# A change to a kernel

A Trainium2 kernel in raw Bass. Each change is traced through the code before it is run; then its result is given, and at the end why.

## The inputs

From the reference program:

~~~python
kernel_name = 'mk_adaln_d1_jaxref_r2_8bb737'
~~~

The reference program's inputs, by name, type and shape:

~~~text
L0_attn_x: float32 [8, 1024, 512]
L0_attn_time_decay: float32 [512]
L0_attn_time_first: float32 [512]
L0_attn_time_mix_key: float32 [1, 1, 512]
L0_attn_time_mix_value: float32 [1, 1, 512]
L0_attn_time_mix_receptance: float32 [1, 1, 512]
L0_attn_Wk: float32 [512, 512]
L0_attn_Wv: float32 [512, 512]
L0_attn_Wr: float32 [512, 512]
L0_attn_Wo: float32 [512, 512]
L0_attn_bo: float32 [512]
L0_ffn_w_gate: float32 [1408, 512]
L0_ffn_w_up: float32 [1408, 512]
L0_ffn_w_down: float32 [512, 1408]
L0_c: float32 [8, 512]
L0_wmod: float32 [512, 3072]
~~~

## The kernel

This version passes the check below. Parts that the changes do not touch are left out, as marked.

~~~python
import numpy as np
import concourse.bass as bass
from concourse import mybir
from contextlib import ExitStack
B, S, H, I = 8, 1024, 512, 1408
P = 128
BLOCK = 16
TILES = B * S // P
SEQ = S // P
KC = H // P
IC = I // P
CH = 2 * P
HALF = I // 2
NB, NBH = H // BLOCK, HALF // BLOCK
PIECE = HALF // 2
MODS = 6
EPS = 1e-5
SX, SW = 16.0, 256.0
SQ = 32.0
TIE = 1.0 + 2.0 ** -21
TINY = 1e-12
C0 = float(round(1.1 * 2 ** 22))
CS_ROOT = float(np.float32(np.sqrt(0.19 * 2 ** 22)))
FIRST, LOOPED = 2, 7
def rwkv_swiglu_kernel(nc, x, time_decay, time_first, share_k, share_v, share_r, wk, wv, wr, wo, bo,
                       w_gate, w_up, w_down, c, wmod, out, mod_dram):
    nc.disable_value_cache = True
    F32, F16, BF16 = mybir.dt.float32, mybir.dt.float16, mybir.dt.bfloat16
    ALU = mybir.AluOpType
    ACT = mybir.ActivationFunctionType
    AX = mybir.AxisListType
    xt = x.rearrange("b (t p) h -> (b t p) h", p=P)
    ot = out.rearrange("b (t p) h -> (b t p) h", p=P)
    ctx = ExitStack()
    with ctx:
        def sb(name, shape, dt):
            return ctx.enter_context(nc.sbuf_tensor(name, shape, dt))
        def sem(name):
            return ctx.enter_context(nc.semaphore(name))
        w_gu = sb("w_gu", [P, KC, 2, 2, I], F16)
        w_dn = sb("w_dn", [P, 2, IC, H], F16)
        w_pr = sb("w_pr", [P, 4, 2, KC, H], F16)
        tab = sb("tab", [P, 5, H], F32)
        a_mod = sb("a_mod", [P, 2, KC, B], F32)
# ... lines 45 to 49 left out
        id32 = sb("id32", [P, P], F32)
        id16 = sb("id16", [P, P], F16)
        mhalf = sb("mhalf", [P, 1], F32)
        zcol = sb("zcol", [P, 3 * KC], F32)
        xa = sb("xa", [P, 2, H], F32)
        st1 = sb("st1", [P, 16], F32)
        mixed = sb("mixed", [P, 3 * (2 * KC * 3 * P + 2 * KC * P)], F16)
        kin = mixed[:, 0:3 * 2 * KC * 3 * P].rearrange("p (m a k n) -> p m a k n", m=3, a=2, k=KC)
        now = mixed[:, 3 * 2 * KC * 3 * P:].bitcast(F32).rearrange("p (m k n) -> p m k n", m=3, k=KC)
        last_xT = mixed[:, 0:2 * KC * P].rearrange("p (a k n) -> p a k n", a=2, k=KC)
        before = sb("before", [P, 3, KC, P + 1], F32)
        ek = sb("ek", [P, 2, CH], F32)
        ekv = sb("ekv", [P, 2, CH], F32)
        th = sb("th", [P, 2, CH], F32)
        num = sb("num", [P, 2, CH + 1], F32)
        den = sb("den", [P, 2, CH + 1], F32)
        carry = sb("carry", [P, 2, KC], F32)
        rw = sb("rw", [P, 2, 2, KC, CH], F16)
        x2 = sb("x2", [P, 4, H], F32)
        st2 = sb("st2", [P, 16], F32)
        hx = sb("hx", [P, H], F32)
        hxl = sb("hxl", [P, 2, H], F16)
        xT = sb("xT", [P, 2, KC, P], F16)
        tq = sb("tq", [P, HALF], F32)
        fin = sb("fin", [P, H], F32)
        sq = sb("sq", [P, HALF], BF16)
        sqx = sb("sqx", [P, H], BF16)
        nq = sb("nq", [P, HALF], F16)
        sg = sb("sg", [P, 2, PIECE], F32)
        h2 = sb("h2", [P, 2, HALF], F32)
        h2l = sb("h2l", [P, 2, 2, HALF], F16)
        h2T = sb("h2T", [P, 2, IC, P], F16)
        amax = sb("amax", [P, 3, NBH], F32)
        inv = sb("inv", [P, 3, NBH], F32)
        sneg = sb("sneg", [P, 3, NBH], F32)
        shi = sb("shi", [P, 3, NBH], BF16)
        slo = sb("slo", [P, 3, NBH], F16)
        bank = [ctx.enter_context(nc.psum_tensor(f"bank{i}", [P, 512], F32)) for i in range(8)]
        bank16 = [b[:, :].bitcast(F16) for b in bank]
        ps_k, ps_v, ps_r, ps_o, ps_t = bank[4], bank[5], bank[0], bank[6], bank[7]
        ps_inv = [ps_t[:, n * NBH:(n + 1) * NBH] for n in range(3)]
        c_in, mix_in, small_in = sem("c_in"), sem("mix_in"), sem("small_in")
        wmod_in = [sem(f"wmod_in{n}") for n in range(2)]
# ... lines 93 to 101 left out
        wd_in = [sem(f"wd_in{n}") for n in range(2)]
        wd_s, wd_v, wd_p, wd_t = (sem(n) for n in ("wd_s", "wd_v", "wd_p", "wd_t"))
        wd_c = sem("wd_c")
        xa_in = [sem(f"xa_in{n}") for n in range(2)]
        xr_in = [sem(f"xr_in{n}") for n in range(4)]
        tab_in = sem("tab_in")
        gb_in = sem("gb_in")
        stored = [sem(f"stored{n}") for n in range(4)]
        ln1_v, ln1_p, ln1_s, ln1_t = (sem(n) for n in ("ln1_v", "ln1_p", "ln1_s", "ln1_t"))
        hT_s = sem("hT_s")
        mix_v = sem("mix_v")
        kinh_s, kinl_p = sem("kinh_s"), sem("kinl_p")
        kvr_t = sem("kvr_t")
        exp_s = sem("exp_s")
        cin_p, cout_p = sem("cin_p"), sem("cout_p")
        wkv_v = sem("wkv_v")
        rwh_s, rwl_p = sem("rwh_s"), sem("rwl_p")
        o_t, o_v, o_p, o_s = sem("o_t"), sem("o_v"), sem("o_p"), sem("o_s")
        bias_p = sem("bias_p")
        aff_p = sem("aff_p")
        xq_v, xq_s, xq_p = sem("xq_v"), sem("xq_s"), sem("xq_p")
        xt_in = sem("xt_in")
        gu_t, sg_s = sem("gu_t"), sem("sg_s")
        h2_v = sem("h2_v")
        hq_v, hq_s, hq_p = sem("hq_v"), sem("hq_s"), sem("hq_p")
        ht_in = [sem(f"ht_in{n}") for n in range(2)]
        dn_t, fin_v, fin_p = sem("dn_t"), sem("fin_v"), sem("fin_p")
        PER = {ln1_v: 2, ln1_p: 3, ln1_s: 1, ln1_t: 1, hT_s: 25, mix_v: 1, kinh_s: 3, kinl_p: 3,
               kvr_t: 3, exp_s: 2, cin_p: 2, cout_p: 2, wkv_v: 12, rwh_s: 1, rwl_p: 1,
               o_t: 1, o_v: 4, o_p: 3, o_s: 1, aff_p: 2, bias_p: 1, xq_v: 8, xq_s: 1, xq_p: 3, xt_in: 16,
               gu_t: 4, sg_s: 4, h2_v: 4, hq_v: 16, hq_s: 2, hq_p: 6, ht_in[0]: 32, ht_in[1]: 32, dn_t: 1, fin_v: 1, fin_p: 1}
        def apart(eng):
            eng.wait_ge(const_p, 1)
        def reg(eng, value):
            if not isinstance(value, int):
                value = eng.to_reg(value)
                apart(eng)
            return value
        def nth(eng, s, turn, k=None):
            t, j = turn
            per = PER[s]
            value = t * (SEQ * per) + (j * per + (per if k is None else k))
            return reg(eng, value) if eng in (nc.gpsimd, nc.sync) else value
        def came(eng, turn, places):
            t, j = turn
            value = t * (SEQ // places * 16) + (j // places + 1) * 16
            return reg(eng, value) if eng in (nc.gpsimd, nc.sync) else value
        def past(turn):
            return not isinstance(turn[0], int) or turn[1] >= 0
        def count(s, turn, k):
            return turn[0] * (SEQ * PER[s]) + (turn[1] * PER[s] + k)
        def at_seq(seq):
            return slice(seq, seq + 1) if isinstance(seq, int) else bass.ds(seq, 1)
        def tile_of(tiles, turn):
            return tiles[rows_of(turn), :]
        def rows_of(turn):
            t, j = turn
            return slice(j * P, (j + 1) * P) if isinstance(t, int) else bass.ds(t * (SEQ * P) + j * P, P)
        def mod_of(seq):
            return mod_dram[at_seq(seq)]
        def both(ps):
            return ps[:, :].rearrange("p (u n) -> p u n", u=2)
        def transpose_h2(s, part):
            rows = h2l[:, :, :, :].rearrange("p a h n -> p a (h n)")
            for n in range(8 * part, min(8 * part + 8, 2 * IC)):
                at, k, a = (n % 8) * P, n // 2, n % 2
                last = nc.tensor.transpose(bank16[1 + part][:, at:at + P], rows[:, a, k * P:(k + 1) * P], id16[:, :])
            last.then_inc(s, 1)
        def runs(turn):
            t, j = turn
            return not isinstance(t, int) or 0 <= j < TILES
        def fills(turn):
            return -5 <= turn[1] < KC - 5
        def ends(turn):
            return TILES - 4 <= turn[1] < TILES
        def apart_row(turn):
            return ends(later(turn, -1)) and turn[1] % 2 == 1
        def row_place(turn):
            return last_xT if apart_row(turn) else xT
        def later(turn, n):
            return turn[0], turn[1] + n
        def ln1_load(sp, n):
            if past(later(n, -2)):
                sp.wait_ge(ln1_t, nth(sp, ln1_t, later(n, -2)))
            sp.dma_start(xa[:, n[1] % 2, :], tile_of(xt, n)).then_inc(xa_in[n[1] % 2], 16)
        def ln1_stats(dve, n):
            dve.wait_ge(xa_in[n[1] % 2], came(dve, n, 2))
            if past(later(n, -1)):
                dve.wait_ge(ln1_p, nth(dve, ln1_p, later(n, -1)))
            nc.vector.bn_stats(st1[:, 0:6], xa[:, n[1] % 2, :]).then_inc(ln1_v, 1)
            aggregate(dve, st1, ln1_v, count(ln1_v, n, 1))
        def ln1_factors(pool, n):
            pool.wait_ge(ln1_v, nth(pool, ln1_v, n))
            if past(later(n, -1)):
                pool.wait_ge(ln1_s, nth(pool, ln1_s, later(n, -1)))
            norm_factors(pool, st1, ln1_p, lambda k: count(ln1_p, n, k))
        def ln1_normal(act, n):
            act.wait_ge(ln1_p, nth(act, ln1_p, n))
            nc.scalar.activation(xa[:, n[1] % 2, :], xa[:, n[1] % 2, :], ACT.Identity, scale=st1[:, 9:10],
                                 bias=st1[:, 11:12]).then_inc(ln1_s, 1)
        def ln1_transpose(pe, n):
            pe.wait_ge(ln1_s, nth(pe, ln1_s, n))
            if past(later(n, -1)):
                pe.wait_ge(hT_s, nth(pe, hT_s, later(n, -1)))
            for k in range(KC):
                last = nc.tensor.transpose(ps_t[:, k * P:(k + 1) * P], xa[:, n[1] % 2, k * P:(k + 1) * P], id32[:, :])
            last.then_inc(ln1_t, 1)
        def slot(n):
            return 2 if n[1] % 2 else (n[1] // 2) % 2
        def ln1_last(act, n):
            if past(later(n, -1)):
                act.wait_ge(mix_v, nth(act, mix_v, later(n, -1)))
            if n[1] % SEQ == 0:
                nc.scalar.copy(before[:, :, :, 0:1], zcol[:, :].rearrange("p (m k n) -> p m k n", m=3, n=1)).then_inc(hT_s, 1)
            else:
                act.wait_ge(hT_s, nth(act, hT_s, later(n, -1)))
                nc.scalar.copy(before[:, :, :, 0:1], before[:, :, :, P:P + 1]).then_inc(hT_s, 1)
        def ln1_share(act, n, dst, table, m):
            seq = n[0] + n[1] // SEQ
            act.wait_ge(ln1_t, nth(act, ln1_t, n))
            for k in range(KC):
                nc.scalar.activation(dst[:, m, k, :], ps_t[:, k * P:(k + 1) * P], ACT.Identity,
                                     scale=table[:, m, 0, k, at_seq(seq)], bias=table[:, m, 1, k, at_seq(seq)]
                                     ).then_inc(hT_s, 1)
        def ln1_before(act, n, m):
            act.wait_ge(hT_s, nth(act, hT_s, n, 1))
            ln1_share(act, n, before[:, :, :, 1:P + 1], a_before, m)
        def ln1_now(act, n, m):
            if past(later(n, -1)):
                act.wait_ge(kinl_p, nth(act, kinl_p, later(n, -1), m + 1))
            ln1_share(act, n, now, a_now, m)
        def each_step(eng, step):
            for j in range(-5, FIRST):
                step((0, j))
            with eng.Fori(0, LOOPED) as t:
                for j in range(FIRST, FIRST + SEQ):
                    step((t, j))
            for j in range(FIRST + LOOPED * SEQ, TILES + 1):
                step((0, j))
        def plain(v):
            return v.rearrange("p (g i j) -> p g i j", j=BLOCK, i=2)
        def plain_scale(v):
            return v.rearrange("p (g i) -> p g i", i=2).unsqueeze(3).to_broadcast([P, v.shape[1] // 2, 2, BLOCK])
        def to_pairs(v):
            return v.rearrange("p (g j i) -> p g i j", j=BLOCK, i=2)
        def paired(v):
            return v.rearrange("p (g j i) -> p g j i", j=BLOCK, i=2)
        def paired_scale(v):
            return v.rearrange("p (g i) -> p g i", i=2).unsqueeze(2).to_broadcast([P, v.shape[1] // 2, BLOCK, 2])
        def quantise(eng, k, src, raw, sq, nb, slot, hi, lo, s, done, tmp=None, grid=None, ready=None, pairs=False, inv_ps=None):
            n = nb * BLOCK
            tmp, grid = tq[:, 0:n] if tmp is None else tmp, nq[:, 0:n] if grid is None else grid
            a, r = amax[:, slot, 0:nb], (inv[:, slot] if inv_ps is None else inv_ps)[:, 0:nb]
            cols, spread = (paired, paired_scale) if pairs else (plain, plain_scale)
# ... lines 256 to 275 left out
            ins.then_inc(s, 1)
        def square(dst, src):
            return nc.scalar.activation(dst, src, ACT.Square, scale=CS_ROOT)
        def scale_parts(eng, nb, slot, factor, s, done):
            n_, h_, l_ = sneg[:, slot, 0:nb], shi[:, slot, 0:nb], slo[:, slot, 0:nb]
            nc.gpsimd.tensor_scalar(n_, amax[:, slot, 0:nb], -factor / 6.0, -factor * TINY, ALU.mult, ALU.min).then_inc(s, 1)
            eng.wait_ge(s, reg(eng, done(1)))
            nc.gpsimd.tensor_copy(h_, n_).then_inc(s, 1)
            eng.wait_ge(s, reg(eng, done(2)))
            nc.gpsimd.tensor_tensor(l_, n_, h_, ALU.subtract).then_inc(s, 1)
        def flat(v):
            return v[:, :, :].rearrange("p a n -> p (a n)")
# ... lines 288 to 303 left out
        def row_scales(eng, blocks, s, done):
            n_, h_, l_ = sneg_w[:, blocks], shi_w[:, blocks], slo_w[:, blocks]
            nc.gpsimd.tensor_scalar(n_, amax_w[:, blocks], -SW / 6.0, -SW * TINY, ALU.mult, ALU.min).then_inc(s, 1)
            eng.wait_ge(s, done(1))
            nc.gpsimd.tensor_copy(h_, n_).then_inc(s, 1)
            eng.wait_ge(s, done(2))
            nc.gpsimd.tensor_tensor(l_, n_, h_, ALU.subtract).then_inc(s, 1)
        def aggregate(eng, st, s, value):
            eng.wait_ge(s, reg(eng, value))
            nc.vector.bn_aggr(st[:, 6:8], st[:, 0:6]).then_inc(s, 1)
        def norm_factors(eng, st, s, done):
            nc.gpsimd.tensor_scalar(st[:, 8:9], st[:, 7:8], EPS, None, ALU.add).then_inc(s, 1)
            eng.wait_ge(s, reg(eng, done(1)))
            nc.gpsimd.tensor_tensor(st[:, 9:10], st[:, 8:9], mhalf[:, :], ALU.pow).then_inc(s, 1)
            eng.wait_ge(s, reg(eng, done(2)))
            nc.gpsimd.tensor_scalar(st[:, 11:12], st[:, 6:7], st[:, 9:10], -1.0, ALU.mult, ALU.mult).then_inc(s, 1)
# ... lines 320 to 327 left out
        NBW = 2 * NB
# ... lines 329 to 334 left out
        def gu_blocks(j):
            return slice(NBW * (j % 2), NBW * (j % 2) + NBW)
# ... lines 337 to 341 left out
        DOWN, PIECES = slice(0, 2 * NBH), [slice(n * H, min(n * H + H, I)) for n in range(3)]
        down_sq = [bank[1 + n][:, 0:v.stop - v.start] for n, v in enumerate(PIECES)]
        down_inv = bank[3][:, PIECES[2].stop - PIECES[2].start:][:, DOWN]
        MOD_BANK = 7
        MOD_ROW = {1: 0, 2: 1, 4: 2, 8: 3, 9: 4, 10: 5}
        SMALL = 3
        PR_FIRST = 2
        AT_MOD = 1
        def parts_of(j):
            n = 2 * (j - PR_FIRST)
            return (n, n + 1) if 0 <= n < 4 * KC else ()
        def wg_done(j, k, m=1):
            if k == 1:
                return max(8 * j - 3, 1)
            if k < 5:
                return 8 * j + k
            return 8 * j + 2 * (k - 5) + (m + 6 if j < IC - 1 else m + 5)
        def pool_done(j, k):
            return 5 * j + k
        def wd_done(r, k, m=2):
            return 12 * r + (k if k < 5 else 3 * k - 10 + m if k < 7 else k + 4)
        def row_tile(w, r):
            return w[r * P:(r + 1) * P, :]
        def gu_cols(m, half, r):
            cols = w_gu[:, :, :, m, r * P:(r + 1) * P]
            return cols.rearrange("p k a (g j i) -> p (k a) i g j", j=BLOCK, i=2)[:, :, half]
        def gu_psum(m, half):
            return bank16[4 + m][:, :].rearrange("p (t g i j) -> p t i g j", t=2 * KC, j=BLOCK, i=2)[:, :, half]
        def chan(v):
            return v.rearrange("(k p) -> p k", p=P)
        def down_load(sp, r):
            sp.dma_start(down_src[r % 2], row_tile(w_down, r)).then_inc(wd_in[r % 2], 16)
        def set_up_sync(sp):
            def rows(j):
                for m, w in enumerate((w_gate, w_up)):
                    sp.dma_start(gu_src[j % 2][:, m, :], row_tile(w, j)).then_inc(wg_in[2 * (j % 2) + m], 16)
            def modulation_weights(m):
                sp.dma_start(wmod_tile[m % 4], wmod.rearrange("(k p) n -> p k n", p=P)[:, :, m * H:(m + 1) * H]
                             ).then_inc(wmod_in[m % 2], 16)
# ... lines 381 to 422 left out
        def set_up_scalar(act):
# ... lines 424 to 426 left out
            def columns(j):
                for m in range(2):
                    act.wait_ge(wg_t, 2 * j + (m + 1))
                    for half in range(2):
                        nc.scalar.copy(gu_cols(m, half, j), gu_psum(m, half)).then_inc(wg_c, 1)
            def modulation(m):
                act.wait_ge(mod_t, m + 1 if m < 2 else m + 1 + AT_MOD)
                row, src = modrow[(0, 1, 2, 4, 3, 5)[m]], bank[MOD_BANK][0:B, :]
                if m in (3, 4):
                    row, src = to_pairs(row), plain(src)
                if m in (1, 4):
                    nc.scalar.activation(row, src, ACT.Identity, bias=1.0).then_inc(mod_s, 1)
                else:
                    nc.scalar.copy(row, src).then_inc(mod_s, 1)
            for j in range(IC):
                act.wait_ge(wg_v, wg_done(j, 4))
# ... lines 443 to 485 left out
        def link(dve, ins):
            mod_count[0] += 1
            ins.then_inc(mod_v, 1)
            dve.wait_ge(mod_v, mod_count[0])
        def share_tables(dve):
            dve.wait_ge(mod_t, 2 + AT_MOD)
            dve.wait_ge(mix_in, 16 * 3)
            link(dve, nc.vector.tensor_scalar(a_mod[:, :, :, :], bank[MOD_BANK][:, 0:2 * KC * B].rearrange("p (m k b) -> p m k b", m=2, k=KC),
                                              SX, None, ALU.mult))
            for m in range(3):
                link(dve, nc.vector.tensor_tensor(a_now[:, m], a_mod[:, :, :, :],
                                                  mixw[:, m, :].unsqueeze(1).unsqueeze(3).to_broadcast([P, 2, KC, B]), ALU.mult))
            link(dve, nc.vector.tensor_tensor(a_before[:, :, :, :, :].rearrange("p m a k b -> p m (a k b)"),
                                              a_mod[:, :, :, :].rearrange("p a k b -> p (a k b)").unsqueeze(1).to_broadcast([P, 3, 2 * KC * B]),
                                              a_now[:, :, :, :, :].rearrange("p m a k b -> p m (a k b)"), ALU.subtract))
        def modulation_ends(dve):
            dve.wait_ge(small_in, 16 * SMALL)
            dve.wait_ge(mod_s, MODS)
            for m in (2, 5):
                g = modrow[m]
                link(dve, nc.vector.scalar_tensor_tensor(clamp[0], g, -1.0, g, ALU.mult, ALU.max))
                link(dve, nc.vector.tensor_scalar(clamp[0], clamp[0], 0.25, None, ALU.max))
                link(dve, nc.vector.tensor_scalar(clamp[1], g, 0.0, 2.0, ALU.is_ge, ALU.mult))
                link(dve, nc.vector.scalar_tensor_tensor(g, clamp[1], -1.0, clamp[0], ALU.add, ALU.mult))
            link(dve, nc.vector.tensor_tensor(hx[0:B, :], hx[0:B, :], modrow[2], ALU.mult))
        MOD_DONE = AT_MOD + 4 + 9
# ... lines 512 to 552 left out
        def set_up_tensor(pe):
            def transpose_gu(j):
                pe.wait_ge(wg_p, pool_done(j, 5))
                for m in range(2):
                    if j > 0:
                        pe.wait_ge(wg_c, 4 * j - 2 + 2 * m)
                    for k in range(KC):
                        for a in range(2):
                            at, ch = (2 * k + a) * P, m * H + k * P
                            last = nc.tensor.transpose(bank16[4 + m][:, at:at + P], gu_parts[a][:, ch:ch + P], id16[:, :])
                    last.then_inc(wg_t, 1)
            def modulation(m):
# ... lines 565 to 571 left out
                if m == 3:
                    pe.wait_ge(hT_s, nth(pe, hT_s, (0, 0)))
                for k in range(KC):
                    last = nc.tensor.matmul(bank[MOD_BANK][0:B, :], cT[:, k, :], wmod_tile[m % 4][:, k, :],
# ... lines 576 to 602 left out
        with nc.Block() as block:
            @block.sync
            def _(sp):
                set_up_sync(sp)
                def step(g):
# ... lines 608 to 624 left out
                    if runs(n2) and (j + 2) % SEQ == 0:
# ... lines 626 to 629 left out
                        sp.dma_start(tab[:, 0:4, :], mod_of(t + (j + 2) // SEQ)[:, 0:4, :].to_broadcast([P, 4, H])
                                     ).then_inc(tab_in, 16)
                    if runs(g) and j % SEQ == 0:
                        if past(o):
                            sp.wait_ge(fin_v, nth(sp, fin_v, o))
# ... lines 635 to 639 left out
                    def transposes(part, first, end):
                        if runs(g):
                            for a in range(2):
                                sp.wait_ge(hq_v, nth(sp, hq_v, g, 8 * part + 7 + a))
                                sp.dma_start_transpose(h2T[:, a, first:end, :], hidden[:, a, first * P:end * P]
                                                       ).then_inc(ht_in[part], 16)
                    def transpose_row():
                        sp.wait_ge(xq_v, nth(sp, xq_v, n))
                        sp.dma_start_transpose(row_place(n)[:, :, :, :].rearrange("p a k n -> p (a k) n"),
                                               hxl[:, :, :].rearrange("p a n -> p (a n)")).then_inc(xt_in, 16)
                    if runs(n) and ends(g):
                        if apart_row(n) and not apart_row(later(n, -2)):
                            sp.wait_ge(kvr_t, nth(sp, kvr_t, later(n, TILES - 1 - n[1])))
                        else:
                            sp.wait_ge(gu_t, nth(sp, gu_t, later(n, -2)))
                        transpose_row()
                    transposes(0, 0, 5)
                    if runs(o):
                        sp.wait_ge(fin_p, nth(sp, fin_p, o))
                        sp.dma_start(tile_of(ot, o), x2[:, o[1] % 4, :]).then_inc(stored[o[1] % 4], 16)
                    transposes(1, 5, IC)
                    if runs(n) and not ends(g):
                        if runs(g):
                            sp.wait_ge(gu_t, nth(sp, gu_t, g))
                        transpose_row()
                    if j in (-5, -4):
                        r = j + 5
                        sp.wait_ge(wd_v, wd_done(r, 4))
                        down_load(sp, r + 2)
                each_step(sp, step)
# ... lines 670 to 672 left out
            def _(pool):
                set_up_gpsimd(pool)
                def low_inputs(n, inputs):
                    at = slot(n) * P
                    for m in inputs:
                        pool.wait_ge(kinh_s, nth(pool, kinh_s, n, m + 1))
                        nc.gpsimd.tensor_tensor(kin[:, m, 1, :, at:at + P], now[:, m],
                                                kin[:, m, 0, :, at:at + P], ALU.subtract).then_inc(kinl_p, 1)
                def step(g):
                    t, j = g
# ... lines 683 to 696 left out
                    def biased_row():
                        pool.wait_ge(xr_in[n2[1] % 4], came(pool, n2, 4))
                        pool.wait_ge(tab_in, reg(pool, (t + (n2[1] // SEQ + 1)) * 16))
                        nc.gpsimd.tensor_tensor(x2[:, n2[1] % 4, :], x2[:, n2[1] % 4, :], tab[:, 0, :], ALU.add).then_inc(bias_p, 1)
# ... lines 701 to 724 left out
                    if runs(o):
                        pool.wait_ge(fin_v, nth(pool, fin_v, o))
                        nc.gpsimd.tensor_tensor(x2[:, o[1] % 4, :], fin[:, :], x2[:, o[1] % 4, :], ALU.add).then_inc(fin_p, 1)
                    if runs(g):
                        pool.wait_ge(hq_v, nth(pool, hq_v, g, 9))
# ... lines 730 to 749 left out
            def _(act):
                set_up_scalar(act)
                def high_inputs(n, inputs):
                    at = slot(n) * P
                    last = (n[0], n[1] - 2 if n[1] % 2 else n[1] - 3)
                    if past(last):
                        act.wait_ge(kvr_t, nth(act, kvr_t, last))
                    act.wait_ge(mix_v, nth(act, mix_v, n))
                    for m in inputs:
                        nc.scalar.copy(kin[:, m, 0, :, at:at + P], now[:, m]).then_inc(kinh_s, 1)
                def silu(g, i):
                    act.wait_ge(gu_t, nth(act, gu_t, g, i + 1))
                    if i >= 2:
                        act.wait_ge(h2_v, nth(act, h2_v, g, i - 1))
                    nc.scalar.activation(sg[:, i % 2, :], bank[2 * (i % 2)][:, 0:PIECE], ACT.Silu,
                                         scale=1.0 / (SQ * SW)).then_inc(sg_s, 1)
                def square_half(g, m):
                    act.wait_ge(hq_v, nth(act, hq_v, g, 8 * m + 4))
                    square(sq[:, :], h2[:, m, :]).then_inc(hq_s, 1)
                def step(g):
# ... lines 770 to 773 left out
                    if runs(p3):
# ... lines 775 to 779 left out
                        act.wait_ge(wkv_v, nth(act, wkv_v, p3))
                        nc.scalar.copy(rw[:, cp, 0, oc:oc + 2, :], th[:, :, :]).then_inc(rwh_s, 1)
                    if runs(g):
                        silu(g, 1)
                    def down_squares():
                        act.wait_ge(wd_v, wd_done(j + 5, 4))
                        if j > -5:
                            act.wait_ge(wd_c, 3 * (j + 5))
                        for piece, sq_ in zip(PIECES, down_sq):
                            square(sq_, down_row[:, piece]).then_inc(wd_s, 1)
                    if j == -5:
                        down_squares()
                    if runs(n5):
                        high_inputs(n5, (0, 1, 2))
                    if fills(g) and j > -5:
                        down_squares()
                    if runs(g):
                        if ends(g):
                            square_half(g, 0)
                        else:
                            silu(g, 2)
                            square_half(g, 0)
                    if runs(q):
                        ln1_normal(act, q)
                    if runs(n):
                        act.wait_ge(xq_v, nth(act, xq_v, n, 4))
                        square(sqx[:, :], hx[:, :]).then_inc(xq_s, 1)
                    if runs(g):
                        if ends(g):
                            silu(g, 2)
                        silu(g, 3)
                        square_half(g, 1)
                    if j < -1:
                        ln1_last(act, q)
                        for m in range(3):
                            ln1_before(act, q, m)
                    if runs(p4):
                        if past(later(p4, -1)):
                            act.wait_ge(wkv_v, nth(act, wkv_v, later(p4, -1)))
                        act.wait_ge(kvr_t, nth(act, kvr_t, p4, 1))
                        nc.scalar.activation(ek[:, :, :], both(ps_k), ACT.Exp, scale=1.0 / (SX * SW)).then_inc(exp_s, 1)
                    if j < -1:
                        for m in range(3):
                            ln1_now(act, q, m)
                    if runs(p4):
                        if past(later(p4, -1)):
                            act.wait_ge(rwl_p, nth(act, rwl_p, later(p4, -1)))
                        act.wait_ge(kvr_t, nth(act, kvr_t, p4, 3))
                        nc.scalar.activation(th[:, :, :], both(ps_r), ACT.Tanh, scale=0.5 / (SX * SW)).then_inc(exp_s, 1)
                    if runs(q) and j >= -1:
                        ln1_last(act, q)
                        for m in range(3):
                            ln1_before(act, q, m)
                    if runs(n2):
# ... lines 834 to 836 left out
                        nc.scalar.activation(to_pairs(hx[:, :]),
                                             plain(x2[:, n2[1] % 4, :]), ACT.Identity,
                                             scale=st2[:, 9:10], bias=st2[:, 11:12]).then_inc(o_s, 1)
                    if runs(q) and j >= -1:
                        for m in range(3):
                            ln1_now(act, q, m)
                    if fills(g):
                        r = j + 5
                        for n in range(3):
                            act.wait_ge(wd_t, r * 3 + (n + 1))
                            a, z = 4 * n, min(4 * n + 4, IC)
                            nc.scalar.copy(w_dn[:, :, a:z, r * P:(r + 1) * P].rearrange("p a i n -> p i a n"),
                                           bank16[1 + n][:, 0:2 * (z - a) * P].rearrange("p (i a n) -> p i a n", a=2, n=P)
                                           ).then_inc(wd_c, 1)
                each_step(act, step)
            @block.vector
            def _(dve):
                set_up_vector(dve)
                def step(g):
                    t, j = g
                    o, n, n2, p4, n5, q = (later(g, k) for k in (-1, 1, 2, 4, 5, 6))
                    attn = ekv[:, :, :].rearrange("p u n -> p (u n)")
                    def q0(k):
                        quantise(dve, k, h2[:, 0, :], h2[:, 0, :], sq, NBH, 0, h2l[:, 0, 0, :], h2l[:, 1, 0, :],
                                 hq_v, lambda k: count(hq_v, g, k), pairs=True, inv_ps=ps_inv[0], ready=lambda: dve.wait_ge(hq_p, nth(dve, hq_p, g, 3)))
                    def q1(k):
                        quantise(dve, k, h2[:, 1, :], h2[:, 1, :], sq, NBH, 1, h2l[:, 0, 1, :], h2l[:, 1, 1, :],
                                 hq_v, lambda k: count(hq_v, g, 8 + k), pairs=True, inv_ps=ps_inv[1], ready=lambda: dve.wait_ge(hq_p, nth(dve, hq_p, g, 6)))
                    def qx(k):
                        quantise(dve, k, hx[:, :], hx[:, :], sqx, NB, 2, hxl[:, 0, :], hxl[:, 1, :],
                                 xq_v, lambda k: count(xq_v, n, k), pairs=True, inv_ps=ps_inv[2], ready=lambda: dve.wait_ge(xq_p, nth(dve, xq_p, n)))
                    def finish_row():
                        dve.wait_ge(xq_s, nth(dve, xq_s, n))
                        qx(5)
                        qx(6)
                        if past(later(n, -1)):
                            dve.wait_ge(xt_in, nth(dve, xt_in, later(n, -1)))
                        qx(7)
                        qx(8)
                    def finish(o):
                        dve.wait_ge(dn_t, nth(dve, dn_t, o))
                        if past(later(o, -1)):
                            dve.wait_ge(fin_p, nth(dve, fin_p, later(o, -1)))
                        dve.wait_ge(gb_in, (t + (o[1] // SEQ + 1)) * 16)
                        nc.vector.scalar_tensor_tensor(fin[:, :], ps_o[:, :], 1.0 / (SQ * SW), tab[:, 4, :],
                                                   ALU.mult, ALU.mult).then_inc(fin_v, 1)
                    if runs(o) and not ends(o):
                        finish(o)
                    if runs(g):
                        gated(g, 0)
                    if runs(q) and not fills(g):
                        ln1_stats(dve, q)
                    if runs(n5):
                        mix(n5)
                    if fills(g):
                        ln1_stats(dve, q)
                        quantise_down(j + 5)
                    if j == -5:
                        modulation_ends(dve)
                    if runs(g):
                        gated(g, 1)
                        if runs(n5):
                            dve.wait_ge(hT_s, nth(dve, hT_s, n5))
                        dve.wait_ge(h2_v, nth(dve, h2_v, g, 2))
                        for k in range(1, 5):
                            q0(k)
                    if runs(o) and ends(o):
                        finish(o)
                    if runs(n):
                        dve.wait_ge(aff_p, nth(dve, aff_p, n))
                        if runs(n5):
                            dve.wait_ge(hT_s, nth(dve, hT_s, n5))
                        for k in range(1, 5):
                            qx(k)
                    if runs(n) and ends(g):
                        finish_row()
                    if runs(g):
                        dve.wait_ge(hq_s, nth(dve, hq_s, g, 1))
                        if ends(g):
                            gated(g, 2)
                        q0(5)
                        q0(6)
                        if not ends(g):
                            gated(g, 2)
                        if past(later(g, -1)):
# ... lines 922 to 984 left out
                def gated(g, i):
                    half, at = i // 2, (i % 2) * PIECE
                    dve.wait_ge(gu_t, nth(dve, gu_t, g, i + 1))
                    dve.wait_ge(sg_s, nth(dve, sg_s, g, i + 1))
                    nc.vector.scalar_tensor_tensor(h2[:, half, at:at + PIECE], bank[2 * (i % 2) + 1][:, 0:PIECE],
                                                   1.0 / (SQ * SW), sg[:, i % 2, :], ALU.mult, ALU.mult).then_inc(h2_v, 1)
                def mix(n):
                    dve.wait_ge(hT_s, nth(dve, hT_s, n))
                    nc.vector.tensor_tensor(now[:, :, :, :], now[:, :, :, :], before[:, :, :, 0:P], ALU.add).then_inc(mix_v, 1)
                def wkv_product(p):
                    dve.wait_ge(cin_p, nth(dve, cin_p, p))
                    dve.wait_ge(exp_s, nth(dve, exp_s, p, 1))
                    dve.wait_ge(kvr_t, nth(dve, kvr_t, p, 2))
                    nc.vector.scalar_tensor_tensor(ekv[:, :, :], both(ps_v), 0.5 * SQ / (SX * SW), ek[:, :, :],
                                                   ALU.mult, ALU.mult).then_inc(wkv_v, 1)
                def wkv_scan(p, n, u):
                    oc = 2 * (p[1] % 2)
                    s, e = ((num, ekv), (den, ek))[n]
                    if p[1] == 0:
                        dve.wait_ge(silu_s, 4)
                    dve.wait_ge(wkv_v, nth(dve, wkv_v, p, 1))
                    nc.vector.tensor_tensor_scan(s[:, u, 1:CH + 1], decay[:, oc + u:oc + u + 1].to_broadcast([P, CH]),
                                                 e[:, u, :], s[:, u, 0:1], ALU.mult, ALU.add).then_inc(wkv_v, 1)
# ... lines 1008 to 1023 left out
            def _(pe):
                set_up_tensor(pe)
                def products(out, left, right):
                    n = len(left)
                    for k in range(n):
                        for i, (a, b) in enumerate(((0, 0), (0, 1), (1, 0))):
                            last = nc.tensor.matmul(out, left[k][a], right[k][b], start=(k == 0 and i == 0),
                                                    stop=(k == n - 1 and i == 2))
                    return last
# ... lines 1033 to 1046 left out
                def gate_and_up(g, i):
                    if i >= 2:
                        pe.wait_ge(sg_s, nth(pe, sg_s, g, i - 1))
                        pe.wait_ge(h2_v, nth(pe, h2_v, g, i - 1))
                    at = (i // 2) * HALF + (i % 2) * PIECE
                    for w in range(2):
                        last = products(bank[2 * (i % 2) + w][:, 0:PIECE],
                                        [[row_place(g)[:, a, k, :] for a in range(2)] for k in range(KC)],
                                        [[w_gu[:, k, a, w, at:at + PIECE] for a in range(2)] for k in range(KC)])
                    last.then_inc(gu_t, 1)
                def step(g):
# ... lines 1058 to 1062 left out
                    elif runs(g):
                        pe.wait_ge(xt_in, nth(pe, xt_in, g))
                        if j == 0:
                            pe.wait_ge(wd_c, 3 * KC)
# ... lines 1067 to 1074 left out
                    def transpose_tile():
                        if runs(g):
                            pe.wait_ge(hq_v, nth(pe, hq_v, g, 12))
                        if runs(later(g, 1)):
                            pe.wait_ge(xq_v, nth(pe, xq_v, later(g, 1), 4))
                        if j == -5:
                            pe.wait_ge(mod_s, MODS)
                        ln1_transpose(pe, q)
# ... lines 1083 to 1085 left out
                    if runs(p):
# ... lines 1087 to 1094 left out
                        if past(later(p, -1)):
                            pe.wait_ge(wkv_v, nth(pe, wkv_v, later(p, -1), 1))
                        for m, dst in enumerate((ps_k, ps_v, ps_r)):
                            pe.wait_ge(kinh_s, nth(pe, kinh_s, tile, m + 1))
                            pe.wait_ge(kinl_p, nth(pe, kinl_p, tile, m + 1))
                            if m == 2 and runs(g):
                                pe.wait_ge(sg_s, nth(pe, sg_s, g, 3))
                            for u in range(2):
                                ch = (oc + u) * P
                                last = products(dst[:, u * CH:(u + 1) * CH],
                                                [[w_pr[:, m, a, k, ch:ch + P] for a in range(2)] for k in range(KC)],
                                                [[pair[:, m, a, k] for a in range(2)] for k in range(KC)])
                            last.then_inc(kvr_t, 1)
                    if runs(q) and j >= -1:
                        transpose_tile()
                    if fills(g):
                        r = j + 5
                        pe.wait_ge(wd_v, wd_done(r, 8))
                        if r > 0:
                            pe.wait_ge(wd_c, 3 * r)
                        for part in range(3):
                            transpose_h2(wd_t, part)
                    n1 = later(g, 1)
                    if ends(g) and runs(n1):
                        pe.wait_ge(xt_in, nth(pe, xt_in, n1))
                        for i in range(2):
                            pe.wait_ge(h2_v, nth(pe, h2_v, g, i + 3))
# ... lines 1122 to 1127 left out
                def down(g, first, end, part):
                    pe.wait_ge(ht_in[part], nth(pe, ht_in[part], g))
                    for k in range(first, end):
                        for i, (a, b) in enumerate(((0, 0), (0, 1), (1, 0))):
                            last = nc.tensor.matmul(ps_o[:, :], h2T[:, a, k, :], w_dn[:, b, k, :],
                                                    start=(k == 0 and i == 0), stop=(k == IC - 1 and i == 2))
                    if end == IC:
                        last.then_inc(dn_t, 1)
                each_step(pe, step)
_INS = ['L0_attn_x', 'L0_attn_time_decay', 'L0_attn_time_first', 'L0_attn_time_mix_key', 'L0_attn_time_mix_value',
        'L0_attn_time_mix_receptance', 'L0_attn_Wk', 'L0_attn_Wv', 'L0_attn_Wr', 'L0_attn_Wo', 'L0_attn_bo',
        'L0_ffn_w_gate', 'L0_ffn_w_up', 'L0_ffn_w_down', 'L0_c', 'L0_wmod']
_OUTS = [((B, S, H), 'float32')]
def kernel(**inputs):
# ... lines 1142 to 1147 left out
    for name in _INS:
        a = _np.ascontiguousarray(inputs[name])
        arrays[f"in_{name}_dram"] = a
        args.append(nc.dram_tensor(f"in_{name}_dram", a.shape, _mybir.dt.from_np(a.dtype), kind="ExternalInput").ap())
    for i, (shape, dtype) in enumerate(_OUTS):
        dt = _mybir.dt.from_np(_np.dtype(dtype))
        args.append(nc.dram_tensor(f"out_{i}_dram", shape, dt, kind="ExternalOutput").ap())
    args.append(nc.dram_tensor("mod_dram", (B, 5, H), _mybir.dt.float32, kind="Internal").ap())
# ... lines 1156 to 1160 left out
~~~

## The check

Each version is built for the chip and then run in the instruction-level simulator with its race detector on. The run must end, and the outputs must be finite and agree with the reference within bounds. A version can fail by a data race, a semaphore race, a deadlock, NaN or inf, wrong values, a read of memory that it has not written, or a refusal by the build. The simulator fills memory that was never written with NaN and refuses most reads of bytes that still belong to an earlier tile.

## Change 1, to the kernel above

~~~diff
--- before.py
+++ after.py
@@ -22,10 +22,11 @@
 C0 = float(round(1.1 * 2 ** 22))
 CS_ROOT = float(np.float32(np.sqrt(0.19 * 2 ** 22)))
 FIRST, LOOPED = 2, 7
+PLANES = 6
 def rwkv_swiglu_kernel(nc, x, time_decay, time_first, share_k, share_v, share_r, wk, wv, wr, wo, bo,
                        w_gate, w_up, w_down, c, wmod, out, mod_dram):
     nc.disable_value_cache = True
-    F32, F16, BF16 = mybir.dt.float32, mybir.dt.float16, mybir.dt.bfloat16
+    F32, F16, BF16, U16 = mybir.dt.float32, mybir.dt.float16, mybir.dt.bfloat16, mybir.dt.uint16
     ALU = mybir.AluOpType
     ACT = mybir.ActivationFunctionType
     AX = mybir.AxisListType
@@ -68,10 +69,14 @@
         x2 = sb("x2", [P, 4, H], F32)
         st2 = sb("st2", [P, 16], F32)
         hx = sb("hx", [P, H], F32)
-        hxl = sb("hxl", [P, 2, H], F16)
+        row16 = sb("row16", [P, 2, H], U16)
+        hxl = row16[:, :, :].bitcast(F16)
         xT = sb("xT", [P, 2, KC, P], F16)
         tq = sb("tq", [P, HALF], F32)
-        fin = sb("fin", [P, H], F32)
+        fin16 = sb("fin16", [P, 2 * H], U16)
+        fin = fin16[:, :].bitcast(F32)
+        planes = row16[:, :, :]
+        planes_T = fin16[:, :].rearrange("p (a n) -> p a n", a=2)
         sq = sb("sq", [P, HALF], BF16)
         sqx = sb("sqx", [P, H], BF16)
         nq = sb("nq", [P, HALF], F16)
@@ -108,6 +113,7 @@
         gb_in = sem("gb_in")
         stored = [sem(f"stored{n}") for n in range(4)]
         ln1_v, ln1_p, ln1_s, ln1_t = (sem(n) for n in ("ln1_v", "ln1_p", "ln1_s", "ln1_t"))
+        split_s, split_in = sem("split_s"), sem("split_in")
         hT_s = sem("hT_s")
         mix_v = sem("mix_v")
         kinh_s, kinl_p = sem("kinh_s"), sem("kinl_p")
@@ -126,7 +132,7 @@
         hq_v, hq_s, hq_p = sem("hq_v"), sem("hq_s"), sem("hq_p")
         ht_in = [sem(f"ht_in{n}") for n in range(2)]
         dn_t, fin_v, fin_p = sem("dn_t"), sem("fin_v"), sem("fin_p")
-        PER = {ln1_v: 2, ln1_p: 3, ln1_s: 1, ln1_t: 1, hT_s: 25, mix_v: 1, kinh_s: 3, kinl_p: 3,
+        PER = {ln1_v: 2, ln1_p: 3, ln1_s: 1, ln1_t: 1, split_s: 1, split_in: 16, hT_s: 25, mix_v: 1, kinh_s: 3, kinl_p: 3,
                kvr_t: 3, exp_s: 2, cin_p: 2, cout_p: 2, wkv_v: 12, rwh_s: 1, rwl_p: 1,
                o_t: 1, o_v: 4, o_p: 3, o_s: 1, aff_p: 2, bias_p: 1, xq_v: 8, xq_s: 1, xq_p: 3, xt_in: 16,
                gu_t: 4, sg_s: 4, h2_v: 4, hq_v: 16, hq_s: 2, hq_p: 6, ht_in[0]: 32, ht_in[1]: 32, dn_t: 1, fin_v: 1, fin_p: 1}
@@ -182,7 +188,10 @@
             return turn[0], turn[1] + n
         def ln1_load(sp, n):
             if past(later(n, -2)):
-                sp.wait_ge(ln1_t, nth(sp, ln1_t, later(n, -2)))
+                if by_planes(later(n, -2)):
+                    sp.wait_ge(hT_s, nth(sp, hT_s, later(n, -2)))
+                else:
+                    sp.wait_ge(ln1_t, nth(sp, ln1_t, later(n, -2)))
             sp.dma_start(xa[:, n[1] % 2, :], tile_of(xt, n)).then_inc(xa_in[n[1] % 2], 16)
         def ln1_stats(dve, n):
             dve.wait_ge(xa_in[n[1] % 2], came(dve, n, 2))
@@ -199,6 +208,25 @@
             act.wait_ge(ln1_p, nth(act, ln1_p, n))
             nc.scalar.activation(xa[:, n[1] % 2, :], xa[:, n[1] % 2, :], ACT.Identity, scale=st1[:, 9:10],
                                  bias=st1[:, 11:12]).then_inc(ln1_s, 1)
+        def by_planes(n):
+            return not isinstance(n[0], int) or n[1] >= PLANES
+        def plane(n):
+            return later(n, -PLANES)
+        def halves(v):
+            return v.bitcast(U16).rearrange("p (n a) -> p a n", a=2)
+        def ln1_split(act, n):
+            act.wait_ge(ln1_s, nth(act, ln1_s, n))
+            act.wait_ge(xt_in, nth(act, xt_in, later(n, -6)))
+            nc.scalar.copy(planes, halves(xa[:, n[1] % 2, :])).then_inc(split_s, 1)
+        def ln1_planes(sp, n):
+            sp.wait_ge(split_s, nth(sp, split_s, plane(n)))
+            sp.dma_start_transpose(planes_T.rearrange("p a (k n) -> p (a k) n", n=P),
+                                   planes.rearrange("p a n -> p (a n)")).then_inc(split_in, 16)
+        def ln1_join(act, n):
+            act.wait_ge(split_in, nth(act, split_in, plane(n)))
+            nc.scalar.copy(halves(xa[:, n[1] % 2, :]), planes_T).then_inc(ln1_t, 1)
+        def tile_T(n):
+            return xa[:, n[1] % 2, :] if by_planes(n) else ps_t[:, :]
         def ln1_transpose(pe, n):
             pe.wait_ge(ln1_s, nth(pe, ln1_s, n))
             if past(later(n, -1)):
@@ -220,7 +248,7 @@
             seq = n[0] + n[1] // SEQ
             act.wait_ge(ln1_t, nth(act, ln1_t, n))
             for k in range(KC):
-                nc.scalar.activation(dst[:, m, k, :], ps_t[:, k * P:(k + 1) * P], ACT.Identity,
+                nc.scalar.activation(dst[:, m, k, :], tile_T(n)[:, k * P:(k + 1) * P], ACT.Identity,
                                      scale=table[:, m, 0, k, at_seq(seq)], bias=table[:, m, 1, k, at_seq(seq)]
                                      ).then_inc(hT_s, 1)
         def ln1_before(act, n, m):
@@ -657,6 +685,8 @@
                     if runs(o):
                         sp.wait_ge(fin_p, nth(sp, fin_p, o))
                         sp.dma_start(tile_of(ot, o), x2[:, o[1] % 4, :]).then_inc(stored[o[1] % 4], 16)
+                    if runs(q) and by_planes(q):
+                        ln1_planes(sp, q)
                     transposes(1, 5, IC)
                     if runs(n) and not ends(g):
                         if runs(g):
@@ -808,6 +838,8 @@
                         if ends(g):
                             silu(g, 2)
                         silu(g, 3)
+                        if runs(q) and by_planes(q):
+                            ln1_split(act, q)
                         square_half(g, 1)
                     if j < -1:
                         ln1_last(act, q)
@@ -818,6 +850,8 @@
                             act.wait_ge(wkv_v, nth(act, wkv_v, later(p4, -1)))
                         act.wait_ge(kvr_t, nth(act, kvr_t, p4, 1))
                         nc.scalar.activation(ek[:, :, :], both(ps_k), ACT.Exp, scale=1.0 / (SX * SW)).then_inc(exp_s, 1)
+                    if runs(q) and by_planes(q):
+                        ln1_join(act, q)
                     if j < -1:
                         for m in range(3):
                             ln1_now(act, q, m)
@@ -871,6 +905,8 @@
                         qx(6)
                         if past(later(n, -1)):
                             dve.wait_ge(xt_in, nth(dve, xt_in, later(n, -1)))
+                        if runs(q) and by_planes(q):
+                            dve.wait_ge(split_in, nth(dve, split_in, plane(q)))
                         qx(7)
                         qx(8)
                     def finish(o):
@@ -878,6 +914,8 @@
                         if past(later(o, -1)):
                             dve.wait_ge(fin_p, nth(dve, fin_p, later(o, -1)))
                         dve.wait_ge(gb_in, (t + (o[1] // SEQ + 1)) * 16)
+                        if runs(n5) and by_planes(n5):
+                            dve.wait_ge(ln1_t, nth(dve, ln1_t, n5))
                         nc.vector.scalar_tensor_tensor(fin[:, :], ps_o[:, :], 1.0 / (SQ * SW), tab[:, 4, :],
                                                    ALU.mult, ALU.mult).then_inc(fin_v, 1)
                     if runs(o) and not ends(o):
@@ -895,7 +933,7 @@
                         modulation_ends(dve)
                     if runs(g):
                         gated(g, 1)
-                        if runs(n5):
+                        if runs(n5) and not by_planes(n5):
                             dve.wait_ge(hT_s, nth(dve, hT_s, n5))
                         dve.wait_ge(h2_v, nth(dve, h2_v, g, 2))
                         for k in range(1, 5):
@@ -904,7 +942,7 @@
                         finish(o)
                     if runs(n):
                         dve.wait_ge(aff_p, nth(dve, aff_p, n))
-                        if runs(n5):
+                        if runs(n5) and not by_planes(n5):
                             dve.wait_ge(hT_s, nth(dve, hT_s, n5))
                         for k in range(1, 5):
                             qx(k)
@@ -1105,7 +1143,7 @@
                                                 [[w_pr[:, m, a, k, ch:ch + P] for a in range(2)] for k in range(KC)],
                                                 [[pair[:, m, a, k] for a in range(2)] for k in range(KC)])
                             last.then_inc(kvr_t, 1)
-                    if runs(q) and j >= -1:
+                    if runs(q) and j >= -1 and not by_planes(q):
                         transpose_tile()
                     if fills(g):
                         r = j + 5
~~~

### Trace

1. The hunks, in order.
- Constants: `PLANES = 6`, dtype `U16`.
- Buffers: `row16` [P,2,H] U16 with `hxl` as its F16 view and `planes` as its U16 view. `fin16` [P,2H] U16 with `fin` as its F32 view and `planes_T` as a [P,2,H] view.
- Semaphores: `split_s` (1 per tile) and `split_in` (16 per tile), both in `PER`.
- `ln1_load`: from tile n-2 = 6 on, waits on `hT_s` instead of `ln1_t`.
- New helpers: `ln1_split`, `ln1_planes`, `ln1_join`, `tile_T`. `ln1_share` reads `tile_T(n)`.
- SP step: `ln1_planes(sp, q)` between the output store and `transposes(1, 5, IC)`.
- ACT step: split after `silu(g, 3)`, join after the Exp.
- DVE step: `split_in` wait before `qx(7)`, `ln1_t` wait in `finish`, two `hT_s` waits limited to tiles below 6.
- PE step: `transpose_tile` only for tiles below 6.

2. Shapes and sizes. `fin16` holds 1024 x 2 = 2048 bytes, as `fin` did with 512 F32. `row16` has the bytes of the old `hxl`. No SBUF growth. A widening bitcast already appears in `mixed[...].bitcast(F32)`. `hxl` and `fin` become APs, and every printed use slices them with full indices.

3. Data path. `halves` turns F32 [P,512] into U16 [P,1024], viewed as (a=2, n=512) with element step 2. ScalarE computes in FP32 internally, per the Trainium skill's ScalarE page. A uint16 is at most 65535, below 2^24, so Copy keeps each value exactly, NaN-like bit patterns included. The DMA transpose sends block (a,k) of `planes` to block (a,k) of `planes_T`: `planes_T[p,a,128k+n] = planes[n,a,128k+p]`. The join interleaves the halves, so `xa[p,128k+n]` is old `xa[n,128k+p]`. That is what `ps_t[:, k*P:(k+1)*P]` held, so `tile_T` has the layout `ln1_share` expects.

4. Transpose legality. The skill's DMA page asks for a 2-byte dtype (it names bf16 and fp16), a partition count that is a multiple of 16, an SBUF destination and an SP/ACT issuer. Source [128,1024] 2-byte on SP matches the form of `transpose_row`. The listed dtypes do not name uint16, a small doubt. The printed transposes are all issued from SP, so no second transposing stream appears.

5. Counts. On SP `plane(q)` should be g, provided `q` is `later(g, 6)` there; SP's definition is among lines left out. On ACT, `q` with `by_planes(q)` begins at j=0 (tile 6): split_s becomes 1 = `nth(.., (0,0))`, and split_in 16. At j=1: 2 and 32. In the loop j runs 2..9 and t 0..6, so actual j=57 uses tile 63, giving split_s 58 = 6*8+10. At j=58 tile 64 does not run. ACT's split sits under `runs(g)`, true from j=0, so every join has its split.

6. Can `ln1_t`, now incremented by two engines, meet a wait wrongly? PE brings it to 6 with tiles 0..5. ACT's join of tile 6 makes it 7. Before that ACT ran `ln1_share` for tile 5, which waits `ln1_t` for 6. The increments are ordered, and `nth(ln1_t, (0,6))` = 7 agrees.

7. `row16`. ACT writes planes at step j after `act.wait_ge(xt_in, nth(act, xt_in, later(n, -6)))`, that is row g's transpose. The next DVE writes of `hxl` are `qx(7)` and `qx(8)` for row j+1. SP's waits on `7 + a` for the sibling quantisation agree with hi at 7 and lo at 8; quantise's body is partly left out. DVE waits `split_in` for g before them, so the planes DMA has read its source. At j=0 split needs xt_in 16, from SP's step -1. Closed by these two waits.

8. `fin16`. At step j SP issues the planes DMA after `sp.wait_ge(fin_p, nth(sp, fin_p, o))`: Pool has read `fin` for row j-1. Join of step j reads after `split_in`. DVE's next `finish`, at step j+1 for row j, waits `ln1_t` for n5 = j+6, exactly that tile. At j=1 that is value 7. At j=58, n5 = 63, joined in step 57; afterwards no planes remain. For j=0 no earlier `fin` row exists. Against the previous join's read, `split_s` follows it on ACT, and ACT's `ln1_share` waited on its `ln1_t`.

9. `xa`. Join overwrites the slot that split read, and it waits on split_in, which follows split_s. The share activations wait `ln1_t` for the join. The next load into that slot waits `hT_s` of tile n-2, 25 counts (1+12+12), hence all reads of the transposed tile.

10. Bank 7 and the dropped `hT_s` waits. Those waits kept DVE's `ps_inv` writes away from ACT's reads of `ps_t`. Tile 5 is the last PE writer, at step -1; at j=0 n5=5 keeps the wait. From tile 6 on ACT reads `xa`. No collision is left in the printed lines.

11. What did PE lose with `transpose_tile`? Its wait on `hq_v` 12 implied gated 2 and 3 had read banks 1 and 3. Does `gate_and_up` of the next row still have cover? It follows `xt_in` of that row, and SP issued that transpose only after `transposes(1, 5, IC)` waited hq_v 16. Near the end the explicit `h2_v` waits `i + 3` remain. The lost `ln1_s` and previous-tile `hT_s` waits precede the current tanh on ACT, so they never ordered its `ps_r` read.

12. Is there a cycle? SP's planes need hq_v 8, fin_p(o) and split_s. Split needs silu 3, whose inputs are gu_t 4 and h2_v 2. DVE reaches `finish_row` waiting `split_in`; for non-end rows its place is in left-out lines, but SP's transpose_row follows both `transposes`, consistent with q0 and q1 done first. In the end steps j>=60 the new wait is inactive. Join blocks tanh, but the Exp increment precedes it, so the WKV product is not held by it.

13. `ln1_load` is the harder place. Its call lies in left-out SP lines. Step -5 treats tile 1 as q, so loading j+6 fits two slots. At step j that waits hT_s of j+4, finished by ACT in step j-2, whose planes SP has already issued. A load of j+8 placed ahead of `ln1_planes` would lock, but no printed line shows that.

14. Forecast: no printed line gives a fault. The riskiest new access is the planes DMA into `fin16`, closed by SP's `fin_p` wait and DVE's `ln1_t` wait in `finish`. The remaining doubt is a deadlock through unseen SP ordering, or a builder objection to the uint16 transpose. A pass is expected.

Verdict before the run: it passes the check (chance of passing: 72 in 100).

### Result

The version passed the check. It also gave the right result on a Trainium2 chip.

## Why change 1 passed

A near version produced NaN or inf:

~~~text
NonfiniteError: hxl has 2098 nan elements, 1.60064697265625%
~~~

From that version to this one:

~~~diff
--- before.py
+++ after.py
@@ -70,10 +70,12 @@
         st2 = sb("st2", [P, 16], F32)
         hx = sb("hx", [P, H], F32)
-        hxl = sb("hxl", [P, 2, H], F16)
+        row16 = sb("row16", [P, 2, H], U16)
+        hxl = row16[:, :, :].bitcast(F16)
         xT = sb("xT", [P, 2, KC, P], F16)
         tq = sb("tq", [P, HALF], F32)
-        fin = sb("fin", [P, H], F32)
-        planes = hxl[:, :, :]
-        planes_T = fin[:, :].bitcast(F16).rearrange("p (a n) -> p a n", a=2)
+        fin16 = sb("fin16", [P, 2 * H], U16)
+        fin = fin16[:, :].bitcast(F32)
+        planes = row16[:, :, :]
+        planes_T = fin16[:, :].rearrange("p (a n) -> p a n", a=2)
         sq = sb("sq", [P, HALF], BF16)
         sqx = sb("sqx", [P, H], BF16)
@@ -216,5 +218,5 @@
             act.wait_ge(ln1_s, nth(act, ln1_s, n))
             act.wait_ge(xt_in, nth(act, xt_in, later(n, -6)))
-            nc.scalar.copy(planes.bitcast(U16), halves(xa[:, n[1] % 2, :])).then_inc(split_s, 1)
+            nc.scalar.copy(planes, halves(xa[:, n[1] % 2, :])).then_inc(split_s, 1)
         def ln1_planes(sp, n):
             sp.wait_ge(split_s, nth(sp, split_s, plane(n)))
@@ -223,5 +225,5 @@
         def ln1_join(act, n):
             act.wait_ge(split_in, nth(act, split_in, plane(n)))
-            nc.scalar.copy(halves(xa[:, n[1] % 2, :]), planes_T.bitcast(U16)).then_inc(ln1_t, 1)
+            nc.scalar.copy(halves(xa[:, n[1] % 2, :]), planes_T).then_inc(ln1_t, 1)
         def tile_T(n):
             return xa[:, n[1] % 2, :] if by_planes(n) else ps_t[:, :]
~~~

The version moves the transpose of tiles 6 and up from TensorE to a DMA that carries raw 16-bit halves of fp32 values. The place most easily broken is the type of the view through which those halves are read. The low half of an fp32 is an arbitrary bit pattern, and some patterns read as F16 are NaN. The lines that keep it right are `row16 = sb("row16", [P, 2, H], U16)` with `planes = row16[:, :, :]`, and the matching `fin16`: with the storage declared U16, the DMA reads `planes` and the join reads `planes_T` through U16 views, and `hxl` and `fin` are bitcast views of the same bytes.

In the near version the storage was `hxl = sb("hxl", [P, 2, H], F16)`, and the copy wrote through `planes.bitcast(U16)`. The message names `hxl` with 2098 NaN elements; 2098 of 128 x 2 x 512 = 131072 is 1.60064697265625%, the whole buffer. So the checker evidently judged the bytes as F16 although they were written as U16; F16 was both the declared type of `hxl` and the type of the `planes` view that the DMA read there, and the message does not tell which of the two decided. That rule comes from the message. The bits themselves were the same in both versions, so the near failure was likely no harm on a chip (not run). Ordering holds through `xt_in` and `split_in` for `row16`, and `fin_p` and `ln1_t` for `fin16`.

The trace in hindsight. The forecast was right. Step 3 is the deciding one for values: uint16 stays below 2^24, so the copy is exact; steps 7 and 8 close the reuse of both buffers. The trace mentions "NaN-like bit patterns" but never asks how a finiteness check would judge them when read through an F16 view, the one point the near version failed on. Step 5's "actual j=57 uses tile 63, giving split_s 58" recounts: 57 + 6 = 63, count 58. Step 6's count of 7 holds.

Steps 5, 7, 12 and 13 rested on left-out lines: SP's `q`, the body of `quantise`, DVE's non-end placement of `finish_row`, the place of `ln1_load`. The result settles these, and step 4's doubt over a uint16 transpose, on simulator and chip.

To carry over. When a change carries raw halves of fp32 through a reused buffer, check the dtype of each view through which the buffer is read, not only the view that writes it: this checker counted the halves in `hxl` as F16 NaN.
